# A change to a kernel

A Trainium2 kernel in raw Bass. Each change is traced through the code before it is run; then its result is given, and at the end why.

## The inputs

From the reference program:

~~~python
kernel_name = 'mk_sandwich_d1_jaxref_r8_4fcaf9'
~~~

The reference program's inputs, by name, type and shape:

~~~text
L0_attn_x: float32 [32, 256, 128]
L0_attn_in_proj_w: float32 [128, 512]
L0_attn_conv_w: float32 [256, 1, 3]
L0_attn_conv_b: float32 [256]
L0_attn_x_proj_w: float32 [256, 288]
L0_attn_dt_proj_w: float32 [256, 256]
L0_attn_dt_proj_b: float32 [256]
L0_attn_out_proj_w: float32 [256, 128]
L0_attn_A_log: float32 [256, 16]
L0_attn_D_param: float32 [256]
L0_ffn_gate_w: float32 [16, 128]
L0_ffn_Wg: float32 [16, 256, 128]
L0_ffn_Wu: float32 [16, 256, 128]
L0_ffn_Wd: float32 [16, 128, 256]
L0_ffn_Ws_g: float32 [256, 128]
L0_ffn_Ws_u: float32 [256, 128]
L0_ffn_Ws_d: float32 [128, 256]
~~~

## The kernel

This version passes the check below. Parts that the changes do not touch are left out, as marked.

~~~python
from contextlib import ExitStack
import numpy as np
import concourse.bass as bass
from concourse import mybir
F32 = mybir.dt.float32
BF16 = mybir.dt.bfloat16
ALU = mybir.AluOpType
ACT = mybir.ActivationFunctionType
AX = mybir.AxisListType
P = 128
EPS = 1e-5
LOG = "natural_log"
LOG_EXP = "natural_log_exp_and_others"
def build(nc, a, out):
    B, S, DM = a["x"].shape
    TOK = B * S
    TILES = TOK // P
    DI = a["w_z"].shape[1]
    H2 = DI // P
    NG = DI // 64
    NSP = 8
    PAIRS = B // 2
    N = 2 * S
    CH = N // P
    STEPS = H2 * 4
    ITEMS = 2 * STEPS
# ... lines 27 to 33 stand in the diff
        def sem(name, ctx=top):
            return ctx.enter_context(nc.semaphore(name))
        X = sb("X", [P, TILES, DM])
        ident = sb("ident", [P, P])
        stats = sb("stats", [P, TILES, 6])
        mv = sb("mv", [P, TILES, 2])
        lnv = sb("lnv", [P, TILES])
        rstd = sb("rstd", [P, TILES])
# ... lines 42 to 56 stand in the diff
            return ctx.enter_context(nc.sbuf_tensor(name, shape, dt))
        def sem(name):
            return ctx.enter_context(nc.semaphore(name))
        w_z = sb("w_z", [P, DI])
# ... lines 61 to 85 stand in the diff
        w_xdT = dup[:, 1, 1, 0, 0, :].rearrange("p (k n) -> p k n", k=2)
        w_dt = dup[:, 1, 1, 0, 1, :].rearrange("p (k n) -> p k n", k=2)
# ... lines 88 to 95 stand in the diff
        SMALL = 16 * len(small)
        x_in = [sem(f"x_in{i}") for i in range(4)]
        w_loaded = sem("w_loaded")
        conv_loaded = sem("conv_loaded")
        id_zero = sem("id_zero")
        id_ready = sem("id_ready")
# ... lines 102 to 106 left out
        skip_ready = sem("skip_ready")
        wp_ready = sem("wp_ready")
        wd_ready = sem("wd_ready")
        stats_ready = sem("stats_ready")
        mv_ready = sem("mv_ready")
        ln_ready = sem("ln_ready")
        rstd_ready = sem("rstd_ready")
# ... lines 114 to 125 stand in the diff
        mp_free = sem("mp_free")
# ... lines 127 to 143 stand in the diff
        BEFORE = (CONV0, CONV1, DELTA0, DELTA1, BC, Z0, Z1)
        before = BEFORE.index
        def place(n, stage):
            if is_at(n, 0):
                return 9 + stage - (stage > OUT)
            if is_at(n, PAIRS - 1):
                return 8 * n + 6
            return 8 * n + 8 + stage
        def over_pairs(eng, body):
            body(0, 0, 0, True, False)
            with eng.Fori(0, (PAIRS - 4) // 2) as j:
                body(2 * j + 1, 1, j, False, False)
                body(2 * j + 2, 0, j + 1, False, False)
            for n in range(PAIRS - 3, PAIRS):
# ... lines 158 to 167 stand in the diff
                if not (isinstance(no, int) and no == 0):
                    pe.wait_ge(mp_free, no)
                u = uz[:, 1 - par, 2:4, :]
                if stage in (CONV0, CONV1):
                    h = stage - CONV0
                    for tap in range(3):
                        last = nc.tensor.matmul(mp[:].rearrange("p (b t) -> p b t", b=2),
                                                w_conv[:, tap, h * P:(h + 1) * P],
                                                xhT[:, bass.ds(2 * m, 2), tap:tap + S], start=(tap == 0), stop=(tap == 2))
                elif stage in (Z0, Z1):
                    h = stage - Z0
                    last = nc.tensor.matmul(mp[:].rearrange("p (b t) -> p b t", b=2),
                                            w_z[:, h * P:(h + 1) * P],
                                            xhT[:, bass.ds(2 * m, 2), 1:S + 1], start=True, stop=True)
                elif stage in (DELTA0, DELTA1):
                    h = stage - DELTA0
                    pe.wait_ge(silu_done, m + 1)
                    for c in range(2):
                        last = nc.tensor.matmul(mp[:], w_delta[:, c, h * P:(h + 1) * P], u[:, c, :],
# ... lines 187 to 193 stand in the diff
                pe.wait_ge(gate_done, 2 * m + 2)
                for c in range(CH):
                    for h in range(H2):
                        last = nc.tensor.matmul(mp[:, c * DM:(c + 1) * DM], uz[:, par, h, c * P:(c + 1) * P],
                                                w_out[:, h, :], start=(h == 0), stop=(h == 1))
                last.then_inc(mp_ready, 1)
# ... lines 200 to 214 stand in the diff
                    if n >= 4:
                        pe.wait_ge(tp_free, n - 3)
                    for c in range(CH):
                        last = nc.tensor.transpose(tp[:, n % 4, c * P:(c + 1) * P], xh[:, n % 4, c, :], ident[:])
                    last.then_inc(tp_ready, 1)
            pe.wait_ge(id_ready, 1)
# ... lines 221 to 224 left out
            pe.wait_ge(tp_free, 1)
            project(CONV0, 0, 0, before(CONV0))
            project(CONV1, 0, 0, before(CONV1))
            for c in range(2):
                for r in range(2):
                    last = nc.tensor.matmul(wp[:, c, 0:DI], w_xdT[:, r, c * P:(c + 1) * P], w_dt[:, r, :],
                                            start=(r == 0), stop=(r == 1))
            last.then_inc(wp_ready, 1)
            pe.wait_ge(wd_ready, 1)
# ... lines 234 to 239 stand in the diff
            project(Z1, 0, 0, before(Z1))
            turn(3)
# ... lines 242 to 259 stand in the diff
                        sums(n, par, s - 1)
                    no = place(n, s)
                    if s == OUT:
                        if not first:
                            output(n - 1, 1 - par, no)
                    elif s in (CONV0, CONV1):
                        if not is_at(n, PAIRS - 2, PAIRS - 1):
                            project(s, n + 2, par, no)
                    elif not last:
# ... lines 269 to 296 stand in the diff
                    h = stage - CONV0
                    last = nc.scalar.activation(uz[:, 1 - par, 2 + h, :], mp[:], ACT.Identity, bias=conv_b[:, h:h + 1])
                elif stage in (Z0, Z1):
# ... lines 300 to 335 stand in the diff
                act.wait_ge(ln_ready, part + 1)
                nc.scalar.activation(rstd[:, t0:t1], lnv[:, t0:t1], ACT.Exp, scale=-0.5).then_inc(rstd_ready, 1)
            def turned(q):
                for n in range(QP * q, QP * q + QP):
                    act.wait_ge(tp_ready, n + 1)
                    nc.scalar.activation(xhT[:, 2 * n:2 * n + 2, 1:S + 1], tp[:, n % 4, :].rearrange("p (b t) -> p b t", b=2),
                                         ACT.Copy).then_inc(tp_free, 1)
            for tile, name in small:
                act.dma_start(tile, a[name]).then_inc(w_loaded, 16)
            act.dma_start(conv_rows, a["conv_w"].unsqueeze(0).broadcast_to([P, 3, DI])).then_inc(conv_loaded, 16)
# ... lines 346 to 348 left out
            nc.scalar.activation(decay[:], decay[:], ACT.Exp).then_inc(exp_ready, 1)
            turned(0)
            act.wait_ge(w_loaded, SMALL)
            evacuate(CONV0, 0, 0, before(CONV0))
            evacuate(CONV1, 0, 0, before(CONV1))
            act.wait_ge(mp_free, 2)
            nc.scalar.activation(uz[:, 1, 2:4, :], uz[:, 1, 2:4, :], ACT.Silu).then_inc(silu_done, 1)
            act.wait_ge(wp_ready, 1)
            nc.scalar.activation(w_delta[:], wp[:, :, 0:DI], ACT.Copy).then_inc(wd_ready, 1)
            nc.scalar.preload_act_table_set(LOG_EXP)
# ... lines 359 to 383 stand in the diff
                            act.wait_ge(mp_free, 8 * n + 6)
                            nc.scalar.activation(uz[:, par, 0:2, :], uz[:, par, 0:2, :], ACT.Silu).then_inc(silu_done, 1)
                        else:
                            evacuate(CONV1, n + 1, 1 - par, 8 if first else 8 * n + 7)
                            act.wait_ge(mp_free, 9 if first else 8 * n + 8)
                            nc.scalar.activation(uz[:, par, :, :], uz[:, par, :, :], ACT.Silu).then_inc(silu_done, 1)
                        nc.scalar.preload_act_table_set(LOG_EXP)
                    elif s == OUT + 1:
                        if not first:
                            evacuate(OUT, n - 1, 1 - par, no)
                    elif s == CONV0 + 1:
                        if not is_at(n, PAIRS - 2, PAIRS - 1):
                            evacuate(CONV0, n + 2, par, no)
# ... lines 397 to 440 stand in the diff
                    if i in (0, 8):
                        pool.wait_ge(dup_in[par][h], 64 * uses + 64)
                    if i == 0:
                        pool.wait_ge(b_in[par], 32 * uses + 32)
                    if i % 2 == 0 and not (first and i < RING):
                        pool.wait_ge(sum_done, STEPS * n + (i - RING) // 2 + 1)
# ... lines 447 to 473 stand in the diff
                    dve.wait_ge(silu_done, n + 2)
                nc.vector.tensor_tensor(uz[:, par, h, :], yp[:], uz[:, par, h, :], ALU.mult).then_inc(gate_done, 1)
            def statistics(t0, t1):
                for t in range(t0, t1):
                    nc.vector.bn_stats(stats[:, t, :], X[:, t, :]).then_inc(stats_ready, 1)
                for t in range(t0, t1):
                    dve.wait_ge(stats_ready, t + 1)
                    nc.vector.bn_aggr(mv[:, t, :], stats[:, t, :]).then_inc(mv_ready, 1)
            def norm(q):
                for n in range(QP * q, QP * q + QP):
                    if n >= 4:
                        dve.wait_ge(tp_ready, n - 3)
                    for c in range(CH):
                        t = CH * n + c
                        nc.vector.tensor_scalar(xh[:, n % 4, c, :], X[:, t, :], mv[:, t, 0:1], rstd[:, t:t + 1],
                                                ALU.subtract, ALU.mult).then_inc(xh_ready, 1)
            nc.vector.memset(eps[:], EPS).then_inc(eps_ready, 1)
            dve.wait_ge(x_in[0], 16)
            statistics(0, QT)
            dve.wait_ge(w_loaded, SMALL)
            nc.vector.tensor_scalar(decay[:], decay[:], 60.0, None, ALU.min).then_inc(decay_ready, 1)
            dve.wait_ge(conv_loaded, 16)
            nc.vector.tensor_tensor(w_conv[:], conv_rows, w_u.unsqueeze(1).broadcast_to([P, 3, DI]), ALU.mult
                                    ).then_inc(wc_ready, 1)
# ... lines 498 to 503 stand in the diff
            dve.wait_ge(exp_ready, 1)
            nc.vector.tensor_scalar(decay[:], decay[:], -1.0, None, ALU.mult).then_inc(decay_ready, 1)
            for i in range(1, 4):
                dve.wait_ge(x_in[i], 16)
# ... lines 508 to 572 stand in the diff
                sp.dma_start(X[:, i * QT:(i + 1) * QT, :], x_v[:, i * QT:(i + 1) * QT, :]).then_inc(x_in[i], 16)
            spread(0, 0, 0)
            spread(1, 1, 0)
            with sp.Fori(0, (PAIRS - 2) // 2) as j:
                spread(2 * j + 2, 0, j + 1)
                spread(2 * j + 3, 1, j + 1)
# ... lines 579 to 585 stand in the diff
    FH = F // P
    PAIRS, N, CH = B // 2, 2 * S, 2 * S // P
    GB = P // E
    GROUPS = B // GB
    SLOTS = E * CAP
    EG = SLOTS // P
    Y = O
    with ExitStack() as ctx:
        def sb(name, shape, dt=F32, c=ctx):
            return c.enter_context(nc.sbuf_tensor(name, shape, dt))
        def ps(name, shape, c):
            return c.enter_context(nc.psum_tensor(name, shape, F32))
        def sems(c, *names):
            return [c.enter_context(nc.semaphore(n)) for n in names]
# ... lines 600 to 616 left out
        with ExitStack() as c:
# ... lines 618 to 630 left out
            tp, lp, yp = ps("tp3", [P, N], c), ps("lp3", [P, N], c), ps("yp3", [P, N], c)
# ... lines 632 to 644 left out
            soft, exp_done, sc_ready, turned_s, found, taken, spread, expanded, w_expanded, sl_ready, sl_out = sems(
# ... lines 646 to 649 left out
            so_ready, mo_ready, lo_ready, ro_ready, on_ready = sems(c, "so_ready", "mo_ready", "lo_ready", "ro_ready", "on_ready")
            sx_ready, mx_ready, lx_ready, rx_ready, x_ready = sems(c, "sx_ready", "mx_ready", "lx_ready", "rx_ready", "x_ready")
# ... lines 652 to 662 left out
            def _(sp):
                for tile, name in ((gate_wT, "gate_wT"), (wsgT, "wsgT"), (wsuT, "wsuT"), (wsdT, "wsdT")):
                    sp.dma_start(tile[:], a[name]).then_inc(wf_loaded, 16)
            @block.gpsimd
            def _(pool):
                nc.gpsimd.memset(mask_e[:], 0.0).then_inc(ones_set, 1)
                nc.gpsimd.memset(mask_b[:], 1.0).then_inc(ones_set, 1)
                nc.gpsimd.iota(i_t[:], pattern=[[1, S]], base=0, channel_multiplier=0).then_inc(iota_ready, 1)
                nc.gpsimd.iota(i_p[:], pattern=[[P, 2]], base=0, channel_multiplier=1).then_inc(iota_ready, 1)
                pool.wait_ge(ones_set, 2)
                nc.gpsimd.affine_select(out=mask_b[:], in_=mask_b[:], compare_op=ALU.is_ge, fill=0.0, base=0,
                                        pattern=[[-E, GB]], channel_multiplier=1).then_inc(masks_ready, 1)
                pool.wait_ge(masks_ready, 1)
                nc.gpsimd.affine_select(out=mask_b[:], in_=mask_b[:], compare_op=ALU.is_ge, fill=0.0, base=E - 1,
                                        pattern=[[E, GB]], channel_multiplier=-1).then_inc(masks_ready, 1)
                for n in range(GB):
                    if n:
# ... lines 680 to 689 stand in the diff
                                            best[:, g].unsqueeze(1).broadcast_to([P, E, CAP]), ALU.mult).then_inc(w_expanded, 1)
            @block.scalar
            def _(act):
                def inverse(g, mvt, r, l, ready, l_ready, r_ready):
                    act.wait_ge(ready, 2 * g + 2)
                    nc.scalar.activation(lno[:, l, bass.ds(g * GT, GT)], mvt[:, bass.ds(g * GT, GT), 1], ACT.Ln,
                                         scale=1.0 / P, bias=eps[:, 0:1]).then_inc(l_ready, 1)
                    act.wait_ge(l_ready, g + 1)
                    nc.scalar.activation(r[:, bass.ds(g * GT, GT)], lno[:, l, bass.ds(g * GT, GT)], ACT.Exp,
                                         scale=-0.5).then_inc(r_ready, 1)
# ... lines 700 to 746 left out
            def _(dve):
# ... lines 748 to 772 left out
                def norm(n, par):
                    if not is_at(n, 0, 1):
                        dve.wait_ge(tp_ready, n - 1)
                    for i in range(CH):
                        ins = normed(dve, xf[:, par, i, :], CH * n + i)
# ... lines 778 to 938 left out
        XG = sb("XG", [P, E, B, CAP])
# ... lines 940 to 957 left out
def is_at(n, *values):
    return isinstance(n, int) and n in values
def gather(nc, XG, normed, idx_x, pick_b, col_t, load_weights, k):
    E, B, CAP = XG.shape[1:]
    SLOTS, GB, DM = E * CAP, pick_b.shape[1], k["DM"]
    with ExitStack() as c:
        def sb(name, shape, dt=F32):
            return c.enter_context(nc.sbuf_tensor(name, shape, dt))
# ... lines 966 to 970 left out
        xp = c.enter_context(nc.psum_tensor("xp", [P, 2, SLOTS], F32))
# ... lines 972 to 1022 left out
            def middle(n, par):
                act.wait_ge(rest_ready, n + 1)
                if not is_at(n, 0, 1):
                    act.wait_ge(xp_ready, n - 1)
                nc.scalar.activation(x_lo[:, par:par + 1, 0], xt[:, bass.ds(n, 1)], ACT.Copy).then_inc(mid_ready, 1)
# ... lines 1028 to 1066 left out
            def low(n, par):
                pool.wait_ge(mid_ready, n + 1)
                nc.gpsimd.tensor_tensor(x_lo[:, par:par + 1, 1], xt[:, bass.ds(n, 1)], x_lo[:, par:par + 1, 0], ALU.subtract
                                        ).then_inc(low_ready, 1)
# ... lines 1071 to 1082 left out
def run_experts(nc, XG, XO, first_out, weights, w_in, load_weights):
    E, B, CAP = XG.shape[1:]
    wg, wu, wd = weights
    FH = wd.shape[2]
    CB = B // 2
    M = CB * CAP
    DM = wd.shape[3]
    BT = P // CAP
    EP = P // CAP
    with ExitStack() as c:
        def sb(name, shape):
            return c.enter_context(nc.sbuf_tensor(name, shape, F32))
# ... lines 1095 to 1097 left out
        dp = c.enter_context(nc.psum_tensor("dpx", [P, 2, M], F32))
# ... lines 1099 to 1182 left out
def scatter(nc, X, Y, made, row_t, slot_i, slot_w, eps, out_v, k):
    S, DM, TILES = k["S"], k["DM"], k["TILES"]
    B, EG = k["B"], len(made)
# ... lines 1186 to 1188 left out
    DE = EG // 2
    AE = EG - DE
    slot_ib, slot_wb = (v[:].rearrange("p e g b -> p e (g b)") for v in (slot_i, slot_w))
    with ExitStack() as c:
        def sb(name, shape):
            return c.enter_context(nc.sbuf_tensor(name, shape, F32))
# ... lines 1195 to 1198 left out
        mean, lnv, rstd, shift = [sb(n, [P, TILES]) for n in ("mean5", "lnv5", "rstd5", "shift5")]
        yp = c.enter_context(nc.psum_tensor("yss", [P, 2, 512], F32))
# ... lines 1201 to 1219 left out
        def _(act):
# ... lines 1221 to 1241 left out
            for g in range(G4):
                for t in range(2 * GB * (g + 1) - AT, 2 * GB * (g + 1)):
                    yt = Y[:, t // 2, t % 2, :]
                    ins = nc.scalar.activation(yt, yt, ACT.Identity, scale=rstd[:, t:t + 1], bias=shift[:, t:t + 1])
# ... lines 1246 to 1248 left out
        def _(dve):
            def places(n, par):
                if not is_at(n, 0, 1):
                    dve.wait_ge(yp_ready, n - 1)
                for e in range(DE):
                    ins = nc.vector.tensor_scalar(put[:, par, e, :], row_t[:], slot_ib[:, e, bass.ds(n, 1)],
# ... lines 1255 to 1287 left out
            def add(g):
# ... lines 1289 to 1325 left out
def lay_out(inputs):
    i = {n.removeprefix("L0_"): np.asarray(v) for n, v in inputs.items()}
    DI, E, F, D = i["attn_out_proj_w"].shape[0], *i["ffn_Wg"].shape
    def rows(w):
        return np.ascontiguousarray(w.reshape(-1, P, w.shape[1]).transpose(1, 0, 2))
    wx = i["attn_x_proj_w"]
    bc = np.concatenate([wx[:, DI + 16:DI + 32], wx[:, DI:DI + 16]], 1)
    return {
        "x": np.ascontiguousarray(i["attn_x"]),
        "w_u": np.ascontiguousarray(i["attn_in_proj_w"][:, 0:DI]),
        "w_z": np.ascontiguousarray(i["attn_in_proj_w"][:, DI:]),
        "conv_w": np.ascontiguousarray(i["attn_conv_w"][:, 0, :].T),
# ... lines 1338 to 1344 stand in the diff
        "dskip": np.ascontiguousarray(i["attn_D_param"].reshape(-1, P).T),
        "gate_wT": np.ascontiguousarray(i["ffn_gate_w"].T),
        "wgT": np.ascontiguousarray(i["ffn_Wg"].transpose(2, 0, 1)),
        "wuT": np.ascontiguousarray(i["ffn_Wu"].transpose(2, 0, 1)),
        "wdT": np.ascontiguousarray(i["ffn_Wd"].reshape(E, D, F // P, P).transpose(3, 0, 2, 1)),
        "wsgT": np.ascontiguousarray(i["ffn_Ws_g"].T),
        "wsuT": np.ascontiguousarray(i["ffn_Ws_u"].T),
        "wsdT": np.ascontiguousarray(i["ffn_Ws_d"].reshape(D, F // P, P).transpose(2, 1, 0)),
    }
~~~

## The check

Each version is built for the chip and then run in the instruction-level simulator with its race detector on. The run must end, and the outputs must be finite and agree with the reference within bounds. A version can fail by a data race, a semaphore race, a deadlock, NaN or inf, wrong values, a read of memory that it has not written, or a refusal by the build. The simulator fills memory that was never written with NaN and refuses most reads of bytes that still belong to an earlier tile.

## Change 1, to the kernel above

~~~diff
--- before.py
+++ after.py
@@ -27,7 +27,7 @@
     SPI = 2
     x_v = a["x"].rearrange("b (c p) d -> p (b c) d", p=P)
     out_v = out.rearrange("b (c p) d -> p (b c) d", p=P)
-    b_rows = nc.dram_tensor("b_rows", (2, 16, N), F32, kind="Internal").ap()
+    bc_rows = nc.dram_tensor("bc_rows", (2, 32, N), F32, kind="Internal").ap()
     with ExitStack() as top:
         def sb(name, shape, dt=F32, ctx=top):
             return ctx.enter_context(nc.sbuf_tensor(name, shape, dt))
@@ -42,15 +42,17 @@
         eps = sb("eps", [P, 1])
         xhT = sb("xhT", [P, B, S + 2])
         O = xhT[:, :, 0:S].rearrange("p b (c d) -> p b c d", d=DM)
-        mamba(nc, a, X, xhT, O, ident, stats, mv, lnv, rstd, eps, x_v, b_rows,
+        x_back = [sem(f"x_back{i}") for i in range(2)]
+        mamba(nc, a, X, xhT, O, ident, stats, mv, lnv, rstd, eps, x_v, bc_rows, x_back,
               dict(B=B, S=S, DM=DM, TILES=TILES, DI=DI, H2=H2, NG=NG, NSP=NSP, PAIRS=PAIRS, N=N,
                    CH=CH, STEPS=STEPS, ITEMS=ITEMS, SPI=SPI))
-        experts(nc, a, X, O, xhT, ident, eps, out_v, dict(B=B, S=S, DM=DM, TILES=TILES))
-def mamba(nc, a, X, xhT, O, ident, stats, mv, lnv, rstd, eps, x_v, b_rows, k):
+        experts(nc, a, X, O, xhT, ident, eps, out_v, x_back, dict(B=B, S=S, DM=DM, TILES=TILES))
+def mamba(nc, a, X, xhT, O, ident, stats, mv, lnv, rstd, eps, x_v, bc_rows, x_back, k):
     B, S, DM, TILES, DI, H2, NG = (k[n] for n in ("B", "S", "DM", "TILES", "DI", "H2", "NG"))
     NSP, PAIRS, N, CH, STEPS, ITEMS, SPI = (
         k[n] for n in ("NSP", "PAIRS", "N", "CH", "STEPS", "ITEMS", "SPI"))
     RING = 8
+    LAG = 4
     SP1 = S + 2
     with ExitStack() as ctx:
         def sb(name, shape, dt=F32):
@@ -61,25 +63,26 @@
         w_conv = sb("w_conv", [P, 3, DI])
         conv_b = sb("conv_b", [P, H2])
         w_delta = sb("w_delta", [P, 2, DI])
-        w_bc = sb("w_bc", [P, 2, P])
+        w_bc = sb("w_bc", [P, 2, 32])
         dt_b = sb("dt_b", [P, H2])
         w_out = sb("w_out", [P, 2, DM])
         decay = sb("decay", [P, NG * NSP])
         dskip = sb("dskip", [P, H2])
+        neg_ident = sb("neg_ident", [P, P])
+        zeros = sb("zeros", [P, 2 * SPI, 1])
         skip_diag = sb("skip_diag", [P, H2, P])
         fold = sb("fold", [P, 64])
-        pick = sb("pick", [P, NSP, P], BF16)
         uz = sb("uz", [P, 2, 4, N])
         dd = sb("dd", [P, 2, H2, N])
-        relux, absx = dd[:, 0], dd[:, 1]
-        onep = sb("onep", [P, H2, N])
+        delta, absx = dd[:, 0], dd[:, 1]
+        relux = sb("relux", [P, H2, N])
+        logx = sb("logx", [P, H2, N])
         dup = sb("dup", [P, 2, 2, H2, 2, N])
-        bcf = sb("bcf", [P, N])
-        c3 = sb("c3", [P, 2, N], BF16)
+        bcf = sb("bcf", [32, N])
         b_dup = sb("b_dup", [P, 2, NSP, N])
+        c_dup = X[:].rearrange("p (k t) d -> p k (t d)", k=2).rearrange("p k (s n) -> p k s n", s=NSP)
         states = sb("states", [P, RING, SPI, N])
-        da = ctx.enter_context(nc.psum_tensor("da", [P, 2, SPI, N], F32))
-        cb = ctx.enter_context(nc.psum_tensor("cb", [P, SPI, N], F32))
+        da = ctx.enter_context(nc.psum_tensor("da", [P, 3, SPI, N], F32))
         yp = ctx.enter_context(nc.psum_tensor("yp", [P, N], F32))
         mp = ctx.enter_context(nc.psum_tensor("mp", [P, N], F32))
         xh = dup[:, 1, 0].rearrange("p h g (c d) -> p (h g) c d", d=DM)
@@ -88,8 +91,8 @@
         w_rest = dup[:, 1, 1, 1].rearrange("p g n -> p (g n)")
         w_u = w_rest[:, 0:DI]
         conv_rows = w_rest[:, DI:4 * DI].rearrange("p (k n) -> p k n", k=3)
-        tp = da[:].rearrange("p k s n -> p (k s) n")
-        wp = cb
+        tp = da[:, 0:2].rearrange("p k s n -> p (k s) n")
+        wp = da[:, 2]
         QT, QP = TILES // 4, PAIRS // 4
         small = [(w_u, "w_u"), (w_z[:], "w_z"), (conv_b[:], "conv_b"), (w_xdT, "w_xdT"), (w_dt, "w_dt"),
                  (w_bc[:], "w_bc"), (dt_b[:], "dt_b"), (w_out[:], "w_out"), (decay[:], "a_log"), (dskip[:], "dskip")]
@@ -114,12 +117,11 @@
         xh_ready = sem("xh_ready")
         tp_ready = sem("tp_ready")
         tp_free = sem("tp_free")
-        da_zeroed = sem("da_zeroed")
         da_ready = sem("da_ready")
         dbu_ready = sem("dbu_ready")
         scan_done = sem("scan_done")
-        hc_ready = sem("hc_ready")
-        cb_ready = sem("cb_ready")
+        hc_dve = sem("hc_dve")
+        hc_pool = sem("hc_pool")
         sum_done = sem("sum_done")
         gate_done = sem("gate_done")
         mp_ready = sem("mp_ready")
@@ -127,17 +129,15 @@
         silu_done = sem("silu_done")
         sp_exp = sem("sp_exp")
         sp_one = sem("sp_one")
-        sp_ready = sem("sp_ready")
+        sp_log = sem("sp_log")
         sp_lost = sem("sp_lost")
-        sp_fixed = sem("sp_fixed")
+        sp_sum = sem("sp_sum")
+        zeros_set = sem("zeros_set")
         delta_ready = sem("delta_ready")
-        du_ready = [sem(f"du_ready{h}") for h in range(H2)]
-        c_hi = sem("c_hi")
-        c_rest = sem("c_rest")
-        c_mid = sem("c_mid")
-        c3_ready = sem("c3_ready")
+        du_ready = sem("du_ready")
         rows_out = [sem(f"rows_out{i}") for i in range(2)]
         b_in = [sem(f"b_in{i}") for i in range(2)]
+        c_in = [sem(f"c_in{i}") for i in range(2)]
         dup_in = [[sem(f"dup_in{i}{h}") for h in range(H2)] for i in range(2)]
         block = ctx.enter_context(nc.Block())
         DELTA0, DELTA1, OUT, BC, Z0, Z1, CONV0, CONV1 = range(8)
@@ -158,10 +158,28 @@
                 body(n, n % 2, n // 2, False, n == PAIRS - 1)
         def item(i):
             return i // 8, SPI * (i % 8 // 2), i % 2
-        def factors_of(i, par):
-            return onep if i == 2 else da[:, (i - (i > 2) + par) % 2]
+        ON_POOL = (1, 4, 7, 10, 13)
+        POOL_C = len(ON_POOL)
+        DVE_C = ITEMS - POOL_C
+        BUFFER = (0, 1, 2, 0, 1, 2, 0, 2, 0, 2, 0, 1, 2, 0, 1, 2)
+        SOFT, SOFT_FIRST, BEFORE_SOFT, AFTER_SOFT = 1, 2, 4, 11
+        def on_pool(i):
+            return i in ON_POOL
+        def pool_c(n, i):
+            return POOL_C * n + sum(j <= i for j in ON_POOL)
+        def dve_c(n, i):
+            return DVE_C * n + i + 1 - sum(j <= i for j in ON_POOL)
+        def user_before(i):
+            j = i - 1
+            while BUFFER[j % ITEMS] != BUFFER[i]:
+                j -= 1
+            return j
+        def soft(m):
+            return da[:, SOFT_FIRST if is_at(m, 0) else SOFT]
         def first_columns(v):
-            return v.rearrange("p k (b t) -> p (k b) t", b=2)[:, :, 0:1]
+            return v.rearrange("p h (b t) -> p (h b) t", b=2)[:, :, 0:1]
+        def rows_count(m):
+            return before(BC) + 1 if is_at(m, 0) else 8 * m + 4
         @block.tensor
         def _(pe):
             def project(stage, m, par, no):
@@ -187,7 +205,7 @@
                                                 start=(c == 0), stop=(c == 1))
                 elif stage == BC:
                     for c in range(2):
-                        last = nc.tensor.matmul(mp[:], w_bc[:, c, :], u[:, c, :], start=(c == 0), stop=(c == 1))
+                        last = nc.tensor.matmul(mp[0:32, :], w_bc[:, c, :], u[:, c, :], start=(c == 0), stop=(c == 1))
                 last.then_inc(mp_ready, 1)
             def output(m, par, no):
                 pe.wait_ge(mp_free, no)
@@ -200,15 +218,26 @@
             def sums(m, par, step):
                 h, q = step // 4, step % 4
                 if q == 0:
-                    if not (isinstance(m, int) and m == 0 and h == 0):
+                    if not (is_at(m, 0) and h == 0):
                         pe.wait_ge(gate_done, 2 * m + h)
                     nc.tensor.matmul(yp[:], skip_diag[:, h, :], uz[:, 1 - par, 2 + h, :], start=True, stop=False,
                                      skip_group_check=True)
+                pe.wait_ge(hc_dve, dve_c(m, 2 * step + 1))
+                if on_pool(2 * step + 1):
+                    pe.wait_ge(hc_pool, pool_c(m, 2 * step + 1))
                 for s in range(SPI):
                     for i in range(2):
                         last = nc.tensor.matmul(yp[64 * i:64 * i + 64, :], fold[:], states[:, (2 * step + i) % RING, s, :],
                                                 start=False, stop=(q == 3 and s == SPI - 1), skip_group_check=True)
                 last.then_inc(sum_done, 1)
+            def softplus(m):
+                pe.wait_ge(sp_lost, m + 1)
+                for h in range(H2):
+                    nc.tensor.matmul(soft(m)[:, h, :], neg_ident[:], logx[:, h, :], start=False, stop=False,
+                                     skip_group_check=True)
+                    last = nc.tensor.matmul(soft(m)[:, h, :], neg_ident[:], relux[:, h, :], start=False, stop=True,
+                                            skip_group_check=True)
+                last.then_inc(sp_sum, 1)
             def turn(q):
                 for n in range(QP * q, QP * q + QP):
                     pe.wait_ge(xh_ready, CH * (n + 1))
@@ -234,6 +263,8 @@
             project(DELTA0, 0, 0, before(DELTA0))
             project(DELTA1, 0, 0, before(DELTA1))
             project(BC, 0, 0, before(BC))
+            pe.wait_ge(skip_ready, H2 + 2)
+            softplus(0)
             turn(1)
             project(Z0, 0, 0, before(Z0))
             turn(2)
@@ -242,18 +273,8 @@
             for no, stage in enumerate((CONV0, CONV1)):
                 project(stage, 1, 1, len(BEFORE) + no)
             pe.wait_ge(tp_free, PAIRS)
-            pe.wait_ge(id_ready, 4)
-            pe.wait_ge(skip_ready, H2 + 1)
             def body(n, par, uses, first, last):
                 for s in range(STEPS):
-                    if not (first and s == 0):
-                        pe.wait_ge(hc_ready, ITEMS * n + 2 * s)
-                    if s == 0:
-                        pe.wait_ge(c3_ready, n + 1)
-                    for i in range(SPI):
-                        mm = nc.tensor.matmul(cb[:, i, :], pick[:, SPI * (s % 4) + i, :], c3[:, par, :],
-                                              start=True, stop=True)
-                    mm.then_inc(cb_ready, 1)
                     if s == 0 and not first:
                         sums(n - 1, 1 - par, STEPS - 1)
                     if s in (1, 2):
@@ -269,28 +290,39 @@
                         project(s, n + 1, 1 - par, no)
                     if s > 2:
                         sums(n, par, s - 1)
+                    if s == 3 and not last:
+                        softplus(n + 1)
             over_pairs(pe, body)
-            pe.wait_ge(hc_ready, ITEMS * PAIRS)
             sums(PAIRS - 1, (PAIRS - 1) % 2, STEPS - 1)
             output(PAIRS - 1, (PAIRS - 1) % 2, 8 * (PAIRS - 1) + 7)
         @block.scalar
         def _(act):
-            def decays(n, par, uses, first, i):
+            def free(n, i):
+                if on_pool(i):
+                    act.wait_ge(scan_done, ITEMS * n + i + 1)
+                else:
+                    act.wait_ge(hc_dve, dve_c(n, i))
+            def decays(n, par, uses, first, last, i):
                 h, s0, g = item(i)
-                factors = factors_of(i, par)
+                factors = da[:, BUFFER[i]]
                 if i in (0, 8):
                     act.wait_ge(dup_in[par][i // 8], 64 * uses + 64)
-                if i == 2:
-                    act.wait_ge(delta_ready, H2 * (n + 1))
-                elif not (first and i < 2):
-                    act.wait_ge(scan_done, ITEMS * n + i - 1 - (i in (3, 4)))
+                j = user_before(i)
+                if not (first and j < 0):
+                    if i == AFTER_SOFT and not last:
+                        act.wait_ge(du_ready, n + 2)
+                    elif j >= 0:
+                        free(n, j)
+                    else:
+                        free(n - 1, j + ITEMS)
+                if (first and j < 0) or i == AFTER_SOFT or not on_pool(j % ITEMS):
+                    nc.scalar.activation(first_columns(factors), zeros[:], ACT.Copy)
                 src = dup[:, par, 0, h, g, :].rearrange("p (b t) -> p b t", b=2)
                 for s in range(SPI):
                     col = (2 * h + g) * NSP + s0 + s
-                    last = nc.scalar.activation(
-                        factors[:, s, :].rearrange("p (b t) -> p b t", b=2)[:, :, 1:S], src[:, :, 1:S],
-                        ACT.Exp, scale=decay[:, col:col + 1])
-                last.then_inc(da_ready, 1)
+                    ins = nc.scalar.activation(factors[:, s, :].rearrange("p (b t) -> p b t", b=2)[:, :, 1:S], src[:, :, 1:S],
+                                               ACT.Exp, scale=decay[:, col:col + 1])
+                ins.then_inc(da_ready, 1)
             def evacuate(stage, m, par, no):
                 act.wait_ge(mp_ready, no + 1)
                 if stage in (CONV0, CONV1):
@@ -300,36 +332,30 @@
                     last = nc.scalar.activation(uz[:, par, stage - Z0, :], mp[:], ACT.Copy)
                 elif stage in (DELTA0, DELTA1):
                     h = stage - DELTA0
-                    if stage == DELTA0 and not is_at(m, 0):
-                        act.wait_ge(delta_ready, H2 * m)
                     nc.scalar.activation(absx[:, h, :], mp[:], ACT.Abs, bias=dt_b[:, h:h + 1])
                     last = nc.scalar.activation(relux[:, h, :], mp[:], ACT.Relu, bias=dt_b[:, h:h + 1])
                 elif stage == OUT:
                     last = nc.scalar.activation(O[:, bass.ds(2 * m, 2)], mp[:].rearrange("p (b c d) -> p b c d", b=2, d=DM),
                                                 ACT.Copy)
                 last.then_inc(mp_free, 1)
-            def softplus(m, no):
+            def negative_exp(m, no):
                 act.wait_ge(mp_free, no + 1)
                 nc.scalar.activation(absx, absx, ACT.Exp, scale=-1.0).then_inc(sp_exp, 1)
+            def log(m):
+                if not is_at(m, 0):
+                    free(m - 1, BEFORE_SOFT)
                 act.wait_ge(sp_exp, m + 1)
-                nc.scalar.activation(onep[:], absx, ACT.Identity, bias=1.0).then_inc(sp_one, 1)
-            def log(m):
-                act.wait_ge(sp_lost, m + 1)
-                nc.scalar.activation(onep[:], onep[:], ACT.Ln).then_inc(sp_ready, 1)
+                nc.scalar.activation(soft(m), absx, ACT.Identity, bias=1.0).then_inc(sp_one, 1)
+                act.wait_ge(sp_one, m + 1)
+                nc.scalar.activation(logx[:], soft(m), ACT.Ln).then_inc(sp_log, 1)
+            def softplus(m):
+                act.wait_ge(sp_sum, m + 1)
+                nc.scalar.activation(delta, soft(m), ACT.Copy, scale=-1.0).then_inc(delta_ready, 1)
             def parts(m, par, uses, no):
                 act.wait_ge(mp_ready, no + 1)
-                if not (isinstance(m, int) and m == 0):
-                    act.wait_ge(c3_ready, m)
+                if not is_at(m, 0):
                     act.wait_ge(rows_out[1 - par], 16 * (uses + par))
-                    if not (isinstance(m, int) and m == 1):
-                        act.wait_ge(cb_ready, STEPS * (m - 1))
-                nc.scalar.activation(bcf[:], mp[:], ACT.Copy)
-                nc.scalar.activation(c3[:, par, :], mp[:], ACT.Copy).then_inc(c_hi, 1)
-                act.wait_ge(c_hi, m + 1)
-                act.sem_inc(mp_free, 1)
-            def middle(m, par):
-                act.wait_ge(c_rest, m + 1)
-                nc.scalar.activation(c3[64:P, par, :], bcf[64:P, :], ACT.Copy).then_inc(c_mid, 1)
+                nc.scalar.activation(bcf[:], mp[0:32, :], ACT.Copy).then_inc(mp_free, 1)
             def inverse(part, t0, t1):
                 act.wait_ge(mv_ready, t1)
                 nc.scalar.activation(lnv[:, t0:t1], mv[:, t0:t1, 1], ACT.Ln, bias=eps[:, 0:1]).then_inc(ln_ready, 1)
@@ -359,25 +385,26 @@
             inverse(1, QT, TILES)
             evacuate(DELTA0, 0, 0, before(DELTA0))
             evacuate(DELTA1, 0, 0, before(DELTA1))
-            softplus(0, before(DELTA1))
+            negative_exp(0, before(DELTA1))
             log(0)
             parts(0, 0, 0, before(BC))
-            middle(0, 0)
+            softplus(0)
             turned(1)
             evacuate(Z0, 0, 0, before(Z0))
             turned(2)
             evacuate(Z1, 0, 0, before(Z1))
             turned(3)
             evacuate(CONV0, 1, 1, len(BEFORE))
-            act.wait_ge(da_zeroed, 1)
+            act.wait_ge(tp_free, PAIRS)
             act.wait_ge(decay_ready, 2)
+            act.wait_ge(zeros_set, 1)
             def body(n, par, uses, first, last):
                 nxt = uses + par if not isinstance(n, int) else (n + 1) // 2
-                if not first:
-                    nc.scalar.preload_act_table_set(LOG_EXP)
                 for s in range(STEPS):
-                    for i in ((0, 2, 1), (3,))[s] if s < 2 else (2 * s, 2 * s + 1):
-                        decays(n, par, uses, first, i)
+                    for i in (2 * s, 2 * s + 1):
+                        decays(n, par, uses, first, last, i)
+                        if i == 6 and not last:
+                            log(n + 1)
                     no = place(n, s - 1)
                     if s == 0:
                         if last:
@@ -397,44 +424,33 @@
                     elif last:
                         pass
                     elif s == BC + 1:
-                        log(n + 1)
+                        softplus(n + 1)
                         parts(n + 1, 1 - par, nxt, no)
                     else:
                         if s == DELTA0 + 1:
                             act.wait_ge(dup_in[par][1], 64 * uses + 64)
                         evacuate(s - 1, n + 1, 1 - par, no)
                         if s == DELTA1 + 1:
-                            softplus(n + 1, no)
-                        if s == Z0 + 1:
-                            middle(n + 1, 1 - par)
+                            negative_exp(n + 1, no)
             over_pairs(act, body)
             evacuate(OUT, PAIRS - 1, (PAIRS - 1) % 2, 8 * (PAIRS - 1) + 7)
             act.wait_ge(mp_free, 8 * (PAIRS - 1) + 8)
         @block.gpsimd
         def _(pool):
-            def delta(m, par):
-                pool.wait_ge(sp_ready, m + 1)
-                pool.wait_ge(sp_fixed, m + 1)
-                pool.wait_ge(silu_done, m + 1)
-                for h in range(H2):
-                    nc.gpsimd.tensor_tensor(dd[:, 0, h], dd[:, 0, h], onep[:, h], ALU.add).then_inc(delta_ready, 1)
-                    pool.wait_ge(delta_ready, H2 * m + h + 1)
-                    nc.gpsimd.tensor_tensor(dd[:, 1, h], dd[:, 0, h], uz[:, 1 - par, 2 + h, :], ALU.mult).then_inc(du_ready[h], 1)
+            def times_c(n, par, uses, i):
+                s0 = item(i)[1]
+                if i == ON_POOL[0]:
+                    pool.wait_ge(c_in[par], 32 * uses + 32)
+                pool.wait_ge(scan_done, ITEMS * n + i + 1)
+                nc.gpsimd.tensor_tensor(states[:, i % RING], states[:, i % RING], c_dup[:, par, s0:s0 + SPI, :], ALU.mult
+                                        ).then_inc(hc_pool, 1)
             nc.gpsimd.memset(ident[:], 0.0).then_inc(id_zero, 1)
-            nc.gpsimd.memset(pick[:], 0.0).then_inc(id_zero, 1)
-            pool.wait_ge(id_zero, 2)
+            pool.wait_ge(id_zero, 1)
             nc.gpsimd.affine_select(out=ident[:], in_=ident[:], compare_op=ALU.not_equal, fill=1.0,
                                     base=0, pattern=[[-1, P]], channel_multiplier=1).then_inc(id_ready, 1)
             nc.gpsimd.memset(xhT[:, :, 0:1], 0.0).then_inc(pads_ready, 1)
             nc.gpsimd.memset(xhT[:, :, SP1 - 1:SP1], 0.0).then_inc(pads_ready, 1)
-            v = pick[:].rearrange("p s (h j) -> p s h j", h=2)
-            for n, off in enumerate((0, 64, 96)):
-                if n:
-                    pool.wait_ge(id_ready, n + 1)
-                nc.gpsimd.affine_select(out=v, in_=v, compare_op=ALU.not_equal, fill=1.0, base=-off,
-                                        pattern=[[-1, NSP], [-NSP, 2], [0, 64]],
-                                        channel_multiplier=1).then_inc(id_ready, 1)
-            delta(0, 0)
+            nc.gpsimd.memset(zeros[:], 0.0).then_inc(zeros_set, 1)
             def body(n, par, uses, first, last):
                 for i in range(ITEMS):
                     h, s0, g = item(i)
@@ -447,27 +463,29 @@
                     nc.gpsimd.tensor_tensor(states[:, i % RING], b_dup[:, par, s0:s0 + SPI, :],
                                             dup[:, par, 1, h, g, :].unsqueeze(1).broadcast_to([P, SPI, N]),
                                             ALU.mult).then_inc(dbu_ready, 1)
-                    if i == 11 and not last:
-                        delta(n + 1, 1 - par)
+                    if on_pool((i - LAG) % ITEMS):
+                        if i >= LAG:
+                            times_c(n, par, uses, i - LAG)
+                        elif not first:
+                            times_c(n - 1, 1 - par, 0, i - LAG + ITEMS)
             over_pairs(pool, body)
+            for i in ON_POOL:
+                if i >= ITEMS - LAG:
+                    times_c(PAIRS - 1, (PAIRS - 1) % 2, 0, i)
         @block.vector
         def _(dve):
-            def softplus(m):
-                dve.wait_ge(sp_one, m + 1)
-                nc.vector.scalar_tensor_tensor(absx, onep[:], -1.0, absx, ALU.add, ALU.subtract).then_inc(sp_lost, 1)
-                dve.wait_ge(sp_lost, m + 1)
-                nc.vector.tensor_tensor(relux, relux, absx, ALU.subtract).then_inc(sp_fixed, 1)
-            def split(m, par):
-                dve.wait_ge(c_hi, m + 1)
-                nc.vector.tensor_tensor(bcf[64:P, :], bcf[64:P, :], c3[64:P, par, :], ALU.subtract).then_inc(c_rest, 1)
-            def low(m, par):
-                dve.wait_ge(c_mid, m + 1)
-                nc.vector.tensor_tensor(c3[96:P, par, :], bcf[96:P, :], c3[96:P, par, :], ALU.subtract).then_inc(c3_ready, 1)
-            def times_c(n, i):
+            def times_c(n, par, i):
+                s0 = item(i)[1]
                 dve.wait_ge(scan_done, ITEMS * n + i + 1)
-                if i % 2 == 0:
-                    dve.wait_ge(cb_ready, STEPS * n + i // 2 + 1)
-                nc.vector.tensor_tensor(states[:, i % RING], states[:, i % RING], cb[:], ALU.mult).then_inc(hc_ready, 1)
+                nc.vector.tensor_tensor(states[:, i % RING], da[:, BUFFER[i]], c_dup[:, par, s0:s0 + SPI, :], ALU.mult
+                                        ).then_inc(hc_dve, 1)
+            def lost(m):
+                dve.wait_ge(sp_log, m + 1)
+                nc.vector.scalar_tensor_tensor(soft(m), soft(m), -1.0, absx, ALU.add, ALU.subtract).then_inc(sp_lost, 1)
+            def inputs(m, par):
+                dve.wait_ge(delta_ready, m + 1)
+                nc.vector.scalar_tensor_tensor(dd[:, 1], soft(m), -1.0, uz[:, 1 - par, 2:4, :], ALU.mult, ALU.mult
+                                               ).then_inc(du_ready, 1)
             def gate(n, par, h):
                 dve.wait_ge(sum_done, STEPS * n + 4 * h + 4)
                 if h == 0:
@@ -498,6 +516,7 @@
             dve.wait_ge(id_ready, 1)
             for h in range(H2):
                 nc.vector.tensor_scalar(skip_diag[:, h, :], ident[:], dskip[:, h:h + 1], None, ALU.mult).then_inc(skip_ready, 1)
+            nc.vector.tensor_scalar(neg_ident[:], ident[:], -1.0, None, ALU.mult).then_inc(skip_ready, 1)
             nc.vector.tensor_tensor(fold[:], ident[:, 0:64], ident[:, 64:P], ALU.add).then_inc(skip_ready, 1)
             dve.wait_ge(rstd_ready, 1)
             norm(0)
@@ -508,65 +527,68 @@
                 statistics(i * QT, (i + 1) * QT)
             dve.wait_ge(rstd_ready, 2)
             norm(1)
-            softplus(0)
-            split(0, 0)
-            low(0, 0)
+            lost(0)
+            inputs(0, 0)
             norm(2)
             norm(3)
-            dve.wait_ge(tp_free, PAIRS)
-            nc.vector.memset(first_columns(da[:].rearrange("p k s n -> p (k s) n")), 0.0).then_inc(da_zeroed, 1)
-            dve.wait_ge(da_zeroed, 1)
             def body(n, par, uses, first, last):
                 for i in range(ITEMS):
+                    ring, factors = states[:, i % RING], da[:, BUFFER[i]]
+                    dve.wait_ge(da_ready, ITEMS * n + i + 1)
+                    dve.wait_ge(dbu_ready, ITEMS * n + i + 1)
+                    to = ring if on_pool(i) else factors
+                    nc.vector.tensor_tensor_scan(to.rearrange("p s t -> p (s t)"), factors.rearrange("p s t -> p (s t)"),
+                                                 ring.rearrange("p s t -> p (s t)"),
+                                                 0.0, ALU.mult, ALU.add).then_inc(scan_done, 1)
+                    if i == 0 and not first:
+                        times_c(n - 1, 1 - par, ITEMS - 1)
                     if i == 1:
-                        dve.wait_ge(delta_ready, H2 * (n + 1))
-                        nc.vector.memset(first_columns(onep[:]), 0.0).then_inc(da_zeroed, 1)
-                    if i == 2:
-                        dve.wait_ge(da_zeroed, n + 2)
-                    dve.wait_ge(da_ready, ITEMS * n + i + 1 + (i == 1))
-                    dve.wait_ge(dbu_ready, ITEMS * n + i + 1)
-                    nc.vector.tensor_tensor_scan(states[:, i % RING].rearrange("p s t -> p (s t)"),
-                                                 factors_of(i, par)[:].rearrange("p s t -> p (s t)"),
-                                                 states[:, i % RING].rearrange("p s t -> p (s t)"),
-                                                 0.0, ALU.mult, ALU.add).then_inc(scan_done, 1)
-                    if i:
-                        times_c(n, i - 1)
-                    elif not first:
-                        times_c(n - 1, ITEMS - 1)
-                    if i == 2 and not first:
+                        dve.wait_ge(c_in[par], 32 * uses + 32)
+                    if i and not on_pool(i - 1):
+                        times_c(n, par, i - 1)
+                    if i == 3 and not first:
                         gate(n - 1, 1 - par, 1)
-                    if i == 10:
+                    if i == 6 and not last:
+                        lost(n + 1)
+                    if i == 9 and not last:
+                        inputs(n + 1, 1 - par)
+                    if i == 11:
                         gate(n, par, 0)
-                    if i == 5 and not last:
-                        softplus(n + 1)
-                    if i == 10 and not last:
-                        split(n + 1, 1 - par)
-                    if i == 12 and not last:
-                        low(n + 1, 1 - par)
             over_pairs(dve, body)
-            times_c(PAIRS - 1, ITEMS - 1)
+            times_c(PAIRS - 1, (PAIRS - 1) % 2, ITEMS - 1)
             gate(PAIRS - 1, (PAIRS - 1) % 2, 1)
             dve.wait_ge(gate_done, 2 * PAIRS)
         @block.sync
         def _(sp):
             def spread(m, par, uses):
-                sp.wait_ge(c_hi, m + 1)
-                if not (isinstance(m, int) and m < 2):
-                    sp.wait_ge(b_in[par], 32 * uses)
-                    sp.wait_ge(dbu_ready, ITEMS * (m - 1))
-                    sp.wait_ge(da_ready, ITEMS * (m - 1))
-                sp.dma_start(b_rows[par], bcf[16:32, :]).then_inc(rows_out[par], 16)
-                sp.wait_ge(rows_out[par], 16 * uses + 16)
-                for sh in range(2):
-                    sp.dma_start(b_dup[64 * sh:64 * sh + 64, par],
-                                 b_rows[par, NSP * sh:NSP * sh + NSP, :].unsqueeze(0).broadcast_to([64, NSP, N])
-                                 ).then_inc(b_in[par], 16)
-                for h in range(H2):
-                    sp.wait_ge(du_ready[h], m + 1)
+                rows = bc_rows[par].rearrange("(k s) n -> k s n", k=4)
+                def broadcast(dst, first, arrived):
+                    for sh in range(2):
+                        sp.dma_start(dst[64 * sh:64 * sh + 64], rows[first + sh].unsqueeze(0).broadcast_to([64, NSP, N])
+                                     ).then_inc(arrived, 16)
+                def channels(h):
                     for g in range(2):
                         for sh in range(2):
                             sp.dma_start(dup[64 * sh:64 * sh + 64, par, :, h, g, :],
                                          dd[64 * g:64 * g + 64, :, h]).then_inc(dup_in[par][h], 16)
+                if not is_at(m, 0, 1):
+                    sp.wait_ge(b_in[par], 32 * uses)
+                    sp.wait_ge(c_in[par], 32 * uses)
+                    sp.wait_ge(dbu_ready, ITEMS * m - ITEMS)
+                    sp.wait_ge(da_ready, ITEMS * m - ITEMS)
+                sp.wait_ge(mp_free, rows_count(m))
+                sp.dma_start(bc_rows[par], bcf[:]).then_inc(rows_out[par], 16)
+                sp.wait_ge(rows_out[par], 16 * uses + 16)
+                broadcast(b_dup[:, par], 2, b_in[par])
+                sp.wait_ge(du_ready, m + 1)
+                channels(0)
+                if is_at(m, 0, 1):
+                    sp.wait_ge(xh_ready, TILES // 2 * (m + 1))
+                else:
+                    sp.wait_ge(hc_pool, POOL_C * (m - 1))
+                    sp.wait_ge(hc_dve, DVE_C * m - DVE_C)
+                broadcast(c_dup[:, par], 0, c_in[par])
+                channels(1)
             for i in range(4):
                 if i == 1:
                     sp.wait_ge(w_loaded, SMALL)
@@ -579,7 +601,13 @@
             for i in range(2):
                 sp.wait_ge(rows_out[i], 16 * PAIRS // 2)
                 sp.wait_ge(b_in[i], 32 * PAIRS // 2)
-def experts(nc, a, X, O, xhT, ident, eps, out_v, k):
+                sp.wait_ge(c_in[i], 32 * PAIRS // 2)
+            for i in range(2):
+                half = slice(i * TILES // 2, (i + 1) * TILES // 2)
+                sp.wait_ge(hc_dve, DVE_C * (PAIRS - 1 + i))
+                sp.wait_ge(hc_pool, POOL_C * (PAIRS - 1 + i))
+                sp.dma_start(X[:, half, :], x_v[:, half, :]).then_inc(x_back[i], 16)
+def experts(nc, a, X, O, xhT, ident, eps, out_v, x_back, k):
     B, S, DM, TILES = (k[n] for n in ("B", "S", "DM", "TILES"))
     E, F = a["wgT"].shape[1:]
     CAP = int(S * 2.0 / E)
@@ -680,10 +708,12 @@
                         pool.wait_ge(masks_ready, n + 2)
                     nc.gpsimd.affine_select(out=mask_e[:], in_=mask_e[:], compare_op=ALU.not_equal, fill=1.0,
                                             base=-E * n, pattern=[[-1, E]], channel_multiplier=1).then_inc(masks_ready, 1)
-                with pool.Fori(0, PAIRS) as n:
-                    pool.wait_ge(on_ready, CH * n + CH)
-                    gx = X[:, bass.ds(CH * n, CH), :].rearrange("p (b c) d -> p b c d", c=2)
-                    nc.gpsimd.tensor_tensor(gx, gx, O[:, bass.ds(2 * n, 2)], ALU.add).then_inc(x_ready, 1)
+                for half in range(2):
+                    pool.wait_ge(x_back[half], 16)
+                    with pool.Fori(half * PAIRS // 2, (half + 1) * PAIRS // 2) as n:
+                        pool.wait_ge(on_ready, CH * n + CH)
+                        gx = X[:, bass.ds(CH * n, CH), :].rearrange("p (b c) d -> p b c d", c=2)
+                        nc.gpsimd.tensor_tensor(gx, gx, O[:, bass.ds(2 * n, 2)], ALU.add).then_inc(x_ready, 1)
                 for g in range(GROUPS):
                     pool.wait_ge(found, GROUPS * (CAP // 8 - 1) + g + 1)
                     nc.gpsimd.tensor_tensor(w_x[:, g].rearrange("p (e c) -> p e c", e=E), me,
@@ -1338,7 +1368,7 @@
         "conv_b": np.ascontiguousarray(i["attn_conv_b"].reshape(-1, P).T),
         "w_xdT": rows(wx[:, 0:DI].T),
         "w_dt": rows(i["attn_dt_proj_w"]),
-        "w_bc": rows(np.concatenate([bc] * 4, 1)),
+        "w_bc": rows(bc),
         "dt_b": np.ascontiguousarray(i["attn_dt_proj_b"].reshape(-1, P).T),
         "w_out": rows(i["attn_out_proj_w"]),
         "a_log": np.ascontiguousarray(i["attn_A_log"].reshape(DI // 64, 64, 2, 8).transpose(2, 1, 0, 3).reshape(P, -1)),
~~~

### Trace

1. Hunks in order.
 - `b_rows` becomes `bc_rows` (2,32,N). `x_back` semaphores are added.
 - SBUF: `w_bc` and `bcf` shrink, `pick` and `c3` go, `neg_ident`, `zeros` and `relux` arrive, `logx` replaces `onep`, and `c_dup` is a view of `X`.
 - PSUM: `cb` goes and `da` grows to three buffers. `tp` is `da[:, 0:2]`, `wp` is `da[:, 2]`.
 - Semaphores: `hc_ready` splits into `hc_dve` and `hc_pool`. `cb_ready` and the c3 family go; `c_in`, `sp_log`, `sp_sum` and `zeros_set` arrive.
 - New tables: `ON_POOL`, `BUFFER`, `dve_c`, `pool_c`, `soft`.
 - PE: `sums` gains waits, and `softplus` accumulates into `soft(m)`.
 - ACT: decays use three buffers; log and softplus are rewritten.
 - Pool: delta goes, `times_c` arrives with LAG 4.
 - DVE: the scan may write PSUM in place; `lost` and `inputs` arrive.
 - SP: `spread` also fills `c_dup`, and X is reloaded for the experts, where Pool waits `x_back`. `lay_out` gives `w_bc` 32 columns.

2. Sizes. `c_dup` needs TILES*DM/2 = NSP*N per half. The eight banks fit N=512: `da` 3*2 banks, `yp` 1, `mp` 1. Then S=256, CH=4, H2=2, STEPS=8, ITEMS=16. SBUF change per partition: +512 +16 +4096 -768 -2048 -2048 = -240 bytes. Space does not grow.

3. Operand legality. Pool's `times_c` touches only `states` and `c_dup`, both SBUF. Each DVE instruction on `soft` or `da` has one PSUM tensor input and fp32 output, which the Trainium skill's PSUM page permits. `zeros` [P,4,1] matches `first_columns` of [P,2,N], and is awaited by `zeros_set`.

4. Can `c_dup` overwrite X early? `spread(0)` waits `xh_ready` 32 and writes tiles 0..31; `spread(1)` waits 64. The norm instructions that read those tiles have signalled. Later refills wait `hc_pool` 5*(m-1) and `hc_dve` 11*(m-1), all of pair m-2. The reload waits the final counts of each half's last pair, and Pool's expert add waits `x_back`. Those lines close the X reuse.

5. `bcf` and `mp_free`. `rows_count(1)` = 12: `place(0, BC)` = 9+3-1 = 11, plus 1. For m=2, `place(1, BC)` = 8+8+3 = 19, count 20 = 8*2+4. For m=15, 123+1 = 124. `parts` waits the previous `rows_out`. The counts agree.

6. Is a `da` buffer reused while live? Item 3 (buffer 0) waits item 0's `hc_dve` of 11n+1; item 5 (buffer 2) waits item 2; item 7 (buffer 2) waits item 5. Pool items leave the factors intact, so `free` waits only `scan_done`. `soft(n+1)` is buffer 1, unused by items 5..10: `log` waits item 4's scan, 16n+5, and item 11 waits `du_ready` n+2. At the first pair `soft(0)` is buffer 2, and item 0's `dup_in` wait of 64 follows `du_ready` 1, hence `inputs(0)`. No overlap of live buffers.

7. Written bits under `softplus`. Its matmuls use `start=False` on ACT/DVE data. The skill's PSUM page says a clear bit makes a matmul overwrite. `wp` set only columns 0..255 of buffer 2, and transposes that clear their bank would leave only the last chunk set in buffer 1. Where the bits are clear at pairs 0 and 1, the value in `soft` that is dropped is `(1+e)-1-e`, a rounding residue near 6e-8; the two products still add up. The effect is finite and tiny; after the first pass all columns' bits are set.

8. Do the sums wait for every product? `sums` for a step reads `states[:, (2 * step + i) % RING]` for i=0 and 1. Its waits are `pe.wait_ge(hc_dve, dve_c(m, 2 * step + 1))` and, `if on_pool(2 * step + 1)`, `pe.wait_ge(hc_pool, pool_c(m, 2 * step + 1))`.
 - Step 0: items 0, 1. Item 1 is on Pool, `hc_pool` 5m+1 is awaited, `hc_dve` 11m+1 covers item 0. Sound.
 - Step 3: items 6, 7. Item 7 is on Pool, `hc_pool` 5m+3 and `hc_dve` 11m+5. Sound.
 - Step 2: items 4, 5. `hc_dve` is awaited at 11m+5+1-2 = 11m+4, which covers item 5. `on_pool(5)` is false, so no `hc_pool` wait. Item 4 is on Pool.
 - Step 5: items 10, 11. Item 11 is not on Pool, item 10 is. Again no `hc_pool` wait.
 - Step 6: items 12, 13, waits `hc_pool`. Sound.

9. Could another chain order Pool's item 4 before step 2? Pool issues `times_c` for item 4 at its i=8, after the dbu of item 8, and writes `states[:, 4]`. DVE's `times_c` for item 5 comes at DVE i=6, needing `dbu_ready` only to item 7. So `hc_dve` 11n+4 can be reached before Pool starts item 4's product. DVE never waits `hc_pool`. PE's other waits before that step in the pair's body are on `gate_done`, `silu_done` and `mp_free`, whose ACT evacuations follow decays 6 and 7: these need `hc_dve` for items 3 and 5, and `log` needs item 4's `scan_done`. None of these implies Pool's multiplication. The only `hc_pool` waiters are PE at odd Pool items and SP, and the earlier one on PE is step 0, at 5m+1, covering item 1 alone.

10. Does the removed code matter here? The old `pe.wait_ge(hc_ready, ...)` counted every item because DVE made all products; the split drops that cover for items 4 and 10. For item 10, Pool's product is at i=14, while DVE's item 11 product at i=12 needs dbu to item 13. Same gap.

11. Deadlock check: Pool at i=8 waits `sum_done` 8n+1, step 0, whose Pool item 1 was done at i=5. DVE's `lost` at i=6 needs `log`, which needs scan 4 only. PE's `softplus` follows at s=3. No cycle appears.

12. Weighing: the riskiest buffer reuses close on explicit waits, and the written-bit effect is tiny. PE's fold matmul reads `states[:, 4]` and `states[:, 2]` (item 10 % 8) while Pool may be writing them, with no semaphore between, in every pair. The race detector should report this before any value is compared; wrong sums would otherwise follow. Forecast: a data race.

Verdict before the run: it fails with a data race (chance of passing: 4 in 100).

### Result

The version failed with a data race.

~~~text
RaceCondition: Single-core race (core 0)
READ(states) without proper synchronization with prior op WRITE(states) which is Pool instruction #21, but this READ is only synchronized with Pool instructions through #18.
Prior Instruction I-1646 :  PL TensorTensor wait:S[scan_done]>=5 out=[dt.float32@states_set+4096:[[8192, 128], [1, 1024]]] in=[dt.float32@states_set+4096:[[8192, 128], [1, 1024]], dt.float32@X_set+2048:[[8192, 128], [1, 1024]]] op=AluOpType.mult  update:S[hc_pool]++1
Current Instruction I-215 :  PE Matmult wait:S[hc_dve]>=4 out=[dt.float32@yp_set:[[512, 64], [1, 512]]] in=[dt.float32@states_set+4096:[[8192, 128], [1, 512]], dt.float32@fold_set:[[64, 128], [1, 64]]] start_tensor_calc=False stop_tensor_calc=False tile_size=(128, 64) tile_position=(0, 0) 
~~~

## Trying a fix

Step 8 of the trace found it. The PE read at `states` offset 4096 with `hc_dve` >= 4 is step 2 at pair 0, and Pool #21, which waits `scan_done` >= 5, is item 4's product. Step 5 with item 10 has the same slip; one test of both items of a step mends both.

~~~diff
--- before.py
+++ after.py
@@ -224,5 +224,5 @@
                                      skip_group_check=True)
                 pe.wait_ge(hc_dve, dve_c(m, 2 * step + 1))
-                if on_pool(2 * step + 1):
+                if on_pool(2 * step) or on_pool(2 * step + 1):
                     pe.wait_ge(hc_pool, pool_c(m, 2 * step + 1))
                 for s in range(SPI):
~~~

`pool_c(m, 2 * step + 1)` gives 5m+2 at step 2 and 5m+4 at step 5, which count items 4 and 10. Pool makes those products at i=8 and i=14, after ring waits for `sum_done` of 8n+1 and 8n+4 only, so the new waits close no cycle. The remaining risk is a second fault hidden behind the first, such as the written bits under `softplus` or the reuse of X; both looked sound, so a pass is likely. Chance of passing: 85 in 100.

The patched version passed the check.

The pass confirms that the `hc_pool` waits at steps 2 and 5 suffice in the simulator; it was not run on a chip, and step 5's wait was never tested alone. The patch cures the fault. Given up is the overlap of those two folds, and of what PE issues behind them, with Pool's products; the printed code shows no other place to mend. "`sum_done` of 8n+1 and 8n+4 only": Pool also waits `scan_done` 16n+5 and 16n+11, and `dup_in` at i=8.

## Why change 1 failed

The deciding rule is in the code and the message: a count of DVE products says nothing of a Pool product that no chain of DVE's waits covers. The Trainium skill's architecture page says engines run in parallel and synchronize only through semaphores, so a chip could sum states not yet multiplied by C (not run). Before the change DVE made every product, and `pe.wait_ge(hc_ready, ITEMS * n + 2 * s)` covered both items of a step.

The trace in hindsight. Steps 8 and 9 decided it.

Step 9, "needing `dbu_ready` only to item 7": at i=6 the wait is 16n+7, so through item 6. Step 10, "needs dbu to item 13": at i=12 the wait is 16n+13, through item 12. Step 11, "needs `log`, which needs scan 4 only": `log` also waits `sp_exp`, and ACT issues it after the decay of item 6, which waits item 3's product. Step 9, "whose ACT evacuations follow decays 6 and 7": that holds from the second pair to the last but one; in the first pair, the one in the message, PE's wait before step 2 is `mp_free` 11, whose last evacuation, DELTA1's, follows decays 4 and 5 only. None changes the finding.

The message's 1024-element slots confirm N=512 in step 2. The patched version keeps the buffer reuse, the X overlay and the written-bit accumulation of steps 4, 6 and 7, which the check accepts.

To carry over. When work on one ring is split between two engines with separate counters, check each consumer that reads several slots: its waits, directly or through another chain of waits, must cover the producer of every slot, not only that of the last.
